# A change to a kernel

A Trainium2 kernel in raw Bass. Each change is traced through the code before it is run; then its result is given, and at the end why.

## The inputs

The reference program's inputs, by name, type and shape:

~~~text
x: float32 [8, 64, 1024]
ctx_2048: float32 [8, 1601, 1024]
mask_BxSx4224_bf0: bool [8, 64, 2112]
L0_xattn_wq: float32 [1024, 1024]
L0_xattn_wk: float32 [1024, 1024]
L0_xattn_wv: float32 [1024, 1024]
L0_xattn_wo: float32 [1024, 1024]
L0_attn_w_qkv: float32 [3072, 1024]
L0_attn_w_out: float32 [1024, 1024]
L0_ffn_Wg: float32 [8, 1024, 1024]
L0_ffn_Wu: float32 [8, 1024, 1024]
L0_ffn_Wd: float32 [8, 1024, 1024]
L0_ffn_Wr: float32 [1024, 8]
L0_ffn_temperature: float32 [1]
~~~

## The kernel

This version passes the check below. Parts that the changes do not touch are left out, as marked.

~~~python
import concourse.bass as bass
from concourse import mybir
from contextlib import ExitStack
F32 = mybir.dt.float32
F32R = mybir.dt.float32r
BF16 = mybir.dt.bfloat16
I32 = mybir.dt.int32
ALU = mybir.AluOpType
ACT = mybir.ActivationFunctionType
AX = mybir.AxisListType
P = 128
B, QL, D, KV = 8, 64, 1024, 1601
C = D // P
TOK = B * QL
TT = TOK // P
H, DH = 16, 64
NE, F = 8, 1024
HALF = 512
UNIT = 2048
RING = 4
AHEAD = RING - 1
# ... lines 22 to 27 left out
U_Q, U_K, U_V = 0, 4, 8
U_KEYS0 = 12
PER_BATCH = 14
U_WO = U_KEYS0 + B * PER_BATCH
U_QKV = U_WO + 4
U_WOUT = U_QKV + 12
U_FFN = U_WOUT + 4
PER_EXPERT = 12
W_FFN = U_FFN - B * PER_BATCH
O_LN1 = 0
# ... lines 38 to 48 stand in the diff
assert NT * P == CAP and 2 * CAP == TOK
ROPE = 3 * DH
LIST = 5
# ... lines 52 to 57 left out
def released():
    silent, table = 0, []
    def unit(sem, value):
        nonlocal silent
        if sem is None:
            silent += 1
            sem, value = "unit_used", silent
        table.append((sem, value))
    def projection(base, groups):
# ... lines 67 to 72 stand in the diff
    for s in range(B + 1):
        if s < B:
            for u in range(7):
                unit(*(("s_ready", 4 * s + (u + 1) // 2 + (u == 6)) if u % 2 or u == 6 else (None, 0)))
# ... lines 77 to 85 stand in the diff
        for g in range(2):
            unit(None, 0)
            unit("y_ready", 4 * e + 2 * (g + 1))
    return table
class Steps:
    def __init__(self, engine, sem):
        self.engine, self.sem, self.n, self.k, self.i, self.per = engine, sem, 0, 0, 0, 0
    def done(self, ins):
        ins.then_inc(self.sem, 1)
        self.k += 1
    def wait(self):
        self.engine.wait_ge(self.sem, self.n + self.k + self.per * self.i)
    def loop(self, i, per):
        self.n, self.k, self.i, self.per = self.n + self.k, 0, i, per
    def end(self, turns):
        assert self.k == self.per, (self.k, self.per)
        self.n, self.k, self.i, self.per = self.n + self.per * turns, 0, 0, 0
def perceiver_block(nc, x_d, ctx_d, keys_d, tail_d, w_d, wr_d, temp_d, ident_d, rope_d, route_d, count_d, out_d):
    with ExitStack() as ctx:
        def sb(name, shape, dt=F32):
            return ctx.enter_context(nc.sbuf_tensor(name, shape, dt))
        def sem(name):
            return ctx.enter_context(nc.semaphore(name))
        new_k_d = nc.dram_tensor("new_keys_t", (P, C, TOK), F32).ap()
        x_mid_d = nc.dram_tensor("x_mid", (P, TT * D), F32).ap()
        new_v_d = nc.dram_tensor("new_values", (TOK, D), F32).ap()
        x_norm_d = nc.dram_tensor("x_norm", (TOK, D), F32).ap()
        ps = ctx.enter_context(nc.psum_tensor("ps", [P, 8, HALF], F32))
        raw = sb("raw", [P, RING, UNIT])
        hi = sb("hi", [P, RING, UNIT], F32R)
        lo = sb("lo", [P, RING, UNIT], F32R)
        xq = sb("xq", [P, (B + 1) * C * QL])
        act_hi = sb("act_hi", [P, C, TOK], F32R)
        act_lo = sb("act_lo", [P, C, TOK], F32R)
        ident = sb("ident", [P, P])
        ident = ident[:, :]
        wr_hi = sb("wr_hi", [P, C, NE], F32R)
        wr_lo = sb("wr_lo", [P, C, NE], F32R)
        eps = sb("eps", [P, 1])
        stats = sb("stats", [P, TT, 2, 6])
        mv = sb("mv", [P, TT, 2])
        std = sb("std", [P, TT])
        rstd = sb("rstd", [P, TT])
        small = sb("small", [P, 15, TT * NE])
        item_w = sb("item_w", [P, TT, ITEMS])
        item_slot = sb("item_slot", [P, TT, ITEMS])
        meta = sb("meta", [P, 1 + NE], I32)
        x = xq[:, 0:TT * D].rearrange("p (t d) -> p t d", t=TT)
        q = xq[:, :].rearrange("p (b c n) -> p b c n", b=B + 1, c=C)
# ... lines 135 to 141 stand in the diff
        landed = [sem(f"landed{s}") for s in range(RING)]
        new_landed = sem("new_landed")
        hi_done = sem("hi_done")
        lo_done = sem("lo_done")
        unit_used = sem("unit_used")
        out_ready = sem("out_ready")
        evacuated = sem("evacuated")
        dve_step = sem("dve_step")
        eps_set = sem("eps_set")
        stats_ready = sem("stats_ready")
# ... lines 152 to 157 stand in the diff
        s_ready = sem("s_ready")
        lorow_ready = sem("lorow_ready")
        s_evac = sem("s_evac")
# ... lines 161 to 171 left out
        ot_split = sem("ot_split")
        tq_ready = sem("tq_ready")
        tq_evac = sem("tq_evac")
        hs_ready = sem("hs_ready")
        hs_used = sem("hs_used")
# ... lines 177 to 180 left out
        hpt_evac = sem("hpt_evac")
        ho_ready = sem("ho_ready")
        ho_hi = sem("ho_hi")
        ho_split = sem("ho_split")
# ... lines 185 to 192 stand in the diff
        edist_ready = sem("edist_ready")
        silu_done = sem("silu_done")
        rope_loaded = sem("rope_loaded")
# ... lines 196 to 217 left out
        with ExitStack() as phase:
# ... lines 219 to 226 left out
            cols = pb("cols", [QL, 4, 2])
# ... lines 228 to 231 left out
            temp = small[:, 14, 31:32]
# ... lines 233 to 243 left out
        with ExitStack() as phase:
            with ExitStack() as early:
                def eb(name, shape, dt=F32):
                    return early.enter_context(nc.sbuf_tensor(name, shape, dt))
                rows = eb("rows", [P, NT, D])
# ... lines 249 to 263 left out
            route_c = pb("route_c", [P, ROUTE])
            places = route_c[:, 0:CAP]
            expert_ids = route_c[:, CAP:CAP + NE]
# ... lines 267 to 273 stand in the diff
            if n == 2 and t >= 2:
                return qkt[:, :, :].rearrange("p (s c) n -> p s (c n)", s=2)[:, t - 2, :]
            return (xn1 if n == 0 else xn2)[:, t % 2, :]
# ... lines 277 to 283 left out
        def _(sp):
            def load(k, src, per=0, i=0, dst=None):
                if k >= RING:
                    sp.wait_ge(lo_done, k - RING + 1 + per * i)
                sp.dma_start(raw[:, k % RING, :] if dst is None else dst, src).then_inc(landed[k % RING], 16)
# ... lines 289 to 336 left out
        def _(pool):
            for f in range(C):
                pool.wait_ge(evacuated, O_QK + C + f + 1)
                pool.dma_start(new_k_d[:, f, :], kvs[:, f % 2, :]).then_inc(kv_stored[f % 2], 16)
            for n in range(8):
                g, t = n // TT, n % TT
                pool.wait_ge(evacuated, O_V + n + 1)
                pool.dma_start(new_v_d[t * P:(t + 1) * P, g * HALF:(g + 1) * HALF],
                               kvs[:, n % 2, :]).then_inc(kv_stored[n % 2], 16)
            pool.wait_ge(q_split, B + 1)
            pool.wait_ge(o_ready, B)
            pool.dma_start(x[:, :, :], x_d.rearrange("(t p) d -> p t d", p=P)).then_inc(x_reloaded, 16)
            pool.wait_ge(ot_split, B)
# ... lines 350 to 358 stand in the diff
            for t in range(TT):
                pool.wait_ge(xn_ready, 2 * TT + t + 1)
                pool.dma_start(x_norm_d[t * P:(t + 1) * P, :], xn_rows(2, t)).then_inc(x_norm_stored, 16)
# ... lines 362 to 388 left out
            with pool.If(more > 0):
                with pool.Fori(0, more) as j:
                    gather(j + NE)
                    scatter(j + NE)
                    pool.wait_ge(scattered, 64 * j + (64 * (NE + 1) + 16))
# ... lines 394 to 400 stand in the diff
                return buf[:, k % RING, 0:C * (KTAIL + QL)]
            if kind == VALUE_LAST:
                return buf[0:KREM, k % RING, :]
# ... lines 404 to 407 left out
        def _(act):
            def split(k, per=0, i=0, kind=None, used=None):
                act.wait_ge(landed[k % RING], 16 * (per // RING) * i + 16 * (k // RING + 1))
                if kind:
                    b2 = (k - U_KEYS0 - 6) // 7
                    act.wait_ge(new_landed, 16 * (b2 + 1) + 16 * (per // 7) * i)
                if used:
                    act.wait_ge(*used)
                elif k >= RING:
                    name, value = free[k - RING + per]
# ... lines 418 to 440 stand in the diff
                split(k + AHEAD)
            def q_hi(s, b, i=0):
                if s >= 2:
                    act.wait_ge(s_ready, 4 * (s - 1) + 8 * i)
                act.activation(qs[:, s % 2, :, 0:QL], q[:, b, :, :], ACT.Copy).then_inc(q_hi_done, 1)
            def score_rows(s, j, i=0):
# ... lines 447 to 449 left out
                if n >= 2:
                    act.wait_ge(s_evac, n - 1 + 8 * i)
                act.activation(lorow[:, j % 2, 0:w], ps[QL:P, j, 0:w], ACT.Copy).then_inc(lorow_ready, 1)
# ... lines 453 to 456 left out
            def ot_hi(s, b, i=0):
                act.wait_ge(ot_ready, s + 1 + 2 * i)
                act.activation(act_hi[:, :, bass.ds(b * QL, QL)], ps[:, 6, :].rearrange("p (c n) -> p c n", c=C),
                               ACT.Copy).then_inc(ot_hi_done, 1)
            def step(s, i=0, loop=False, nxt=True):
                per = 2 * PER_BATCH if loop else 0
                k0 = U_KEYS0 + 7 + PER_BATCH * s
                for pos in range(0 if nxt else 7, PER_BATCH):
# ... lines 465 to 475 left out
                    if pos == (4 if nxt else 7):
                        if not nxt:
                            ot_hi(s - 1, s - 1)
                        for h, (a, e) in enumerate(((0, 8), (8, NCH))):
                            act.wait_ge(pt_ready, 2 * s + h + 1 + 4 * i)
                            act.activation(pt[:, a:e, 0:QL],
                                           ps[:, 4 + h, 0:(e - a) * QL].rearrange("p (k n) -> p k n", n=QL),
                                           ACT.Copy).then_inc(pt_hi_done, 1)
# ... lines 484 to 487 left out
                    if pos == 13:
                        act.wait_ge(o_ready, s + 1 + 2 * i)
                        act.activation(olo[:, :], ps[QL:P, 6:8, :].rearrange("p a n -> p (a n)"),
                                       ACT.Copy).then_inc(olo_ready, 1)
                if not nxt:
                    split(k + AHEAD)
            act.wait_ge(evacuated, O_QK + C)
# ... lines 495 to 501 left out
            step(0)
            with act.Fori(0, 3) as i:
# ... lines 504 to 549 stand in the diff
            act.activation(small[:, 5, :], small[:, 4, :], ACT.Exp, scale=-1.0 / 0.1).then_inc(edist_ready, 1)
            act.activation(small[:, 6, :], small[:, 4, :], ACT.Exp, scale=-1.0 / 0.3).then_inc(edist_ready, 1)
            def turned_hi(e):
                for b in range(4):
                    act.wait_ge(rows_turned, 4 * e + (b + 1))
                    act.activation(xg[:, 2 * b:2 * b + 2, 0:CAP],
                                   ps[:, TURN_BANK + b, :].rearrange("p (c n) -> p c n", c=2),
                                   ACT.Copy).then_inc(xg_hi, 1)
# ... lines 558 to 587 left out
        def _(dve):
            steps = Steps(dve, dve_step)
            def split(k, per=0, i=0, kind=None):
# ... lines 591 to 632 stand in the diff
            dve.memset(q[:, B, :, :], 0.0)
            for k in range(U_Q, U_V):
                split(k + AHEAD)
                for j in range(2):
                    f = 2 * k + j
                    dve.wait_ge(out_ready, O_QK + f + 1)
                    if f < C:
                        dve.tensor_copy(q[:, 0:B, f, :], ps[:, f % 4, :].rearrange("p (b n) -> p b n", b=B))\
                           .then_inc(evacuated, 1)
                    else:
                        if f >= C + 2:
                            dve.wait_ge(kv_stored[f % 2], 16 * ((f - C) // 2))
                        dve.tensor_copy(kvs[:, f % 2, :], ps[:, f % 4, :]).then_inc(evacuated, 1)
            for k in range(U_V, U_KEYS0):
                split(k + AHEAD)
                g, half = (k - U_V) // 2, (k - U_V) % 2
                if half:
                    for t in range(TT):
                        n = g * TT + t
                        dve.wait_ge(out_ready, O_V + n + 1)
# ... lines 653 to 677 left out
            def step(s, i=0, loop=False, nxt=True):
                per = 2 * PER_BATCH if loop else 0
                k0 = U_KEYS0 + 7 + PER_BATCH * s
                for pos in range(0 if nxt else 7, PER_BATCH):
# ... lines 682 to 704 left out
                    if pos == 13:
# ... lines 706 to 710 left out
                        steps.wait()
                        dve.tensor_scalar(O[:, :], O[:, :], rinv[:, s % 2:s % 2 + 1], None,
                                          ALU.mult).then_inc(o_norm, 1)
# ... lines 714 to 725 left out
            with dve.Fori(0, 3) as i:
                steps.loop(i, 4)
                step(1, i, True)
# ... lines 729 to 758 stand in the diff
                steps.done(dve.tensor_tensor(a.rearrange("p (h d) -> p h d", d=DH),
                                             ps[:, bank, :].rearrange("p (h d) -> p h d", d=DH), cos8, ALU.mult))
                pw = ps[:, bank, :].rearrange("p (h n w) -> p h n w", n=DH // 2, w=2)
                bw = b.rearrange("p (h n w) -> p h n w", n=DH // 2, w=2)
                for w in range(2):
                    steps.done(dve.tensor_tensor(bw[:, :, :, w], pw[:, :, :, 1 - w],
# ... lines 765 to 791 stand in the diff
                steps.done(dve.tensor_reduce(hmx, s3, AX.X, ALU.max))
                steps.wait()
                dve.tensor_tensor(s3, s3, hmx.unsqueeze(2).to_broadcast([P, H, DH]),
                                  ALU.subtract).then_inc(hs_shifted, 1)
            def heads_norm(t):
                s3 = sc[:, t % 2, :].rearrange("p (h n) -> p h n", n=DH)
                dve.wait_ge(hs_exp, t + 1)
                steps.done(dve.tensor_reduce(hsum, s3, AX.X, ALU.add))
                steps.wait()
                steps.done(dve.reciprocal(hinv, hsum))
                steps.wait()
                dve.tensor_tensor(s3, s3, hinv.unsqueeze(2).to_broadcast([P, H, DH]),
                                  ALU.mult).then_inc(hp_ready, 1)
# ... lines 805 to 821 stand in the diff
                return small[:, j, :].rearrange("p (t e) -> p t e", e=NE)
            def dep(ins):
                steps.done(ins)
                steps.wait()
# ... lines 826 to 833 stand in the diff
            dep(dve.tensor_scalar(sm(7), sm(3), LOWER, None, ALU.is_ge))
            dep(dve.scalar_tensor_tensor(out=sm(7), in0=sm(3), scalar=UPPER, in1=sm(7),
                                         op0=ALU.is_le, op1=ALU.mult))
            dep(dve.tensor_scalar(sm(8), sm(3), -1.0, CENTER, ALU.mult, ALU.add))
            dep(dve.tensor_scalar(sm(9), sm(3), CENTER, None, ALU.subtract))
            dve.tensor_tensor(sm(4), sm(8), sm(9), ALU.max).then_inc(dist_ready, 1)
# ... lines 840 to 988 left out
        def _(pe):
            def unit_ready(k, per=0, i=0):
                pe.wait_ge(lo_done, k + 1 + per * i)
            def three(out, a_hi, a_lo, b_hi, b_lo, first, last):
# ... lines 993 to 1010 stand in the diff
                    wait(j)
                    for c in range(C):
                        at = slice(j * D + c * P, j * D + (c + 1) * P)
                        ins = three(ps[:, out(j), :], hi[:, k % RING, at], lo[:, k % RING, at],
                                    act_hi[:, c, :], act_lo[:, c, :], c == 0, c == C - 1)
                    yield ins
            def projection(u0, base, first_bank=4, per=0, i=0, out_per=0, before=lambda half, t: None):
                for g in range(2):
                    bank = (first_bank + 4 * g) % 8
                    for half in range(2):
                        k = u0 + 2 * g + half
                        ins = None
                        unit_ready(k, per, i)
                        for t in range(TT):
                            if g == 0:
                                before(half, t)
                            if half == 0:
                                pe.wait_ge(evacuated, base + 4 * g + t - 7 + out_per * i)
                            for c in range(4):
                                cc = 4 * half + c
                                rows = slice(t * P, (t + 1) * P)
                                cols = slice(c * HALF, (c + 1) * HALF)
                                ins = three(ps[:, bank + t, :], act_hi[:, cc, rows], act_lo[:, cc, rows],
                                            hi[:, k % RING, cols], lo[:, k % RING, cols], cc == 0, cc == C - 1)
                            if half == 1:
# ... lines 1036 to 1050 stand in the diff
                j = u // 2
                if u == 0:
                    pe.wait_ge(q_split, s + 1 + 2 * i)
                if u % 2 == 0:
                    if s == 0:
                        pe.wait_ge(evacuated, O_V + 4 + j + 1)
                    else:
                        pe.wait_ge(s_evac, 4 * (s - 1) + j + 1 + 8 * i)
# ... lines 1059 to 1061 left out
                for c in range(n):
                    cc = 4 * (u % 2) + c
# ... lines 1064 to 1079 left out
            def step(s, i=0, loop=False, nxt=True):
# ... lines 1081 to 1101 left out
                for u in range(7):
                    k = k0 + u + (7 if nxt else 0)
                    if u == 0:
                        pe.wait_ge(pt_split, 2 * s + 1 + 4 * i)
                        if s > 0:
                            pe.wait_ge(o_evac, s + 2 * i)
                            pe.wait_ge(ot_split, s + 2 * i)
# ... lines 1109 to 1124 left out
                score_block(0, u)
            step(0)
            with pe.Fori(0, 3) as i:
# ... lines 1128 to 1208 stand in the diff
            for t in range(TT):
                ins = pe.matmul(ps[:, 1, 0:NE], ones, member[:, t, :], start=(t == 0), stop=(t == TT - 1))
            ins.then_inc(counts_ready, 1)
# ... lines 1212 to 1234 left out
            def item(e, u0, first, more):
# ... lines 1236 to 1258 left out
                for g in range(2):
                    for half in range(2):
# ... lines 1261 to 1268 left out
                        for n in range(NT):
                            for c in range(4):
                                cc = 4 * half + c
                                rows_of = slice(n * P, (n + 1) * P)
                                cols = slice(c * HALF, (c + 1) * HALF)
# ... lines 1274 to 1351 left out
~~~

## The check

Each version is built for the chip and then run in the instruction-level simulator with its race detector on. The run must end, and the outputs must be finite and agree with the reference within bounds. A version can fail by a data race, a semaphore race, a deadlock, NaN or inf, wrong values, a read of memory that it has not written, or a refusal by the build. The simulator fills memory that was never written with NaN and refuses most reads of bytes that still belong to an earlier tile.

## Change 1, to the kernel above

~~~diff
--- before.py
+++ after.py
@@ -38,11 +38,9 @@
 O_QK = O_LN1 + 8
 O_V = O_QK + 16
 O_WO = O_V + 8
-O_LN2 = O_WO + 8
-O_QKV = O_LN2 + 8
+O_QKV = O_WO + 8
 O_WOUT = O_QKV + 24
-O_LN3 = O_WOUT + 8
-O_FFN = O_LN3 + 8
+E_WOUT = O_WOUT - 8
 CAP = 256
 NT = CAP // P
 ITEMS = 2 * NE
@@ -67,6 +65,10 @@
         for g in range(groups):
             unit(None, 0)
             unit("out_ready", base + 4 * (g + 1))
+    def by_tile(base):
+        for g in range(2):
+            for half in range(2):
+                unit("out_ready", base + 4 * (g + 1))
     for k in range(8):
         unit("out_ready", O_QK + 2 * (k + 1))
     projection(O_V, 2)
@@ -77,9 +79,10 @@
         if s > 0:
             for u in range(7):
                 unit(*(("o_ready", s) if u == 6 else (None, 0)))
-    projection(O_WO, 2)
-    projection(O_QKV, 6)
-    projection(O_WOUT, 2)
+    by_tile(O_WO)
+    projection(O_QKV, 4)
+    by_tile(O_QKV + 16)
+    by_tile(O_WOUT)
     for e in range(NE):
         for f in range(8):
             unit("gu_ready", 8 * e + f + 1)
@@ -135,7 +138,7 @@
         x_loaded = [sem(f"x_loaded{t}") for t in range(TT)]
         x_reloaded = sem("x_reloaded")
         x_mid_stored = sem("x_mid_stored")
-        x_mid_loaded = sem("x_mid_loaded")
+        x_mid_loaded = [sem(f"x_mid_loaded{t}") for t in range(TT)]
         ident_loaded = sem("ident_loaded")
         router_loaded = sem("router_loaded")
         temp_loaded = sem("temp_loaded")
@@ -152,6 +155,9 @@
         std_ready = sem("std_ready")
         xn_ready = sem("xn_ready")
         ln_hi = sem("ln_hi")
+        ln_turned = sem("ln_turned")
+        ln_lo = sem("ln_lo")
+        v_copied = sem("v_copied")
         kv_stored = [sem(f"kv_stored{s}") for s in range(2)]
         q_hi_done = sem("q_hi_done")
         q_split = sem("q_split")
@@ -185,8 +191,6 @@
         wr_hi_done = sem("wr_hi_done")
         wr_split = sem("wr_split")
         logits_ready = sem("logits_ready")
-        logits_out = sem("logits_out")
-        logits_turned = sem("logits_turned")
         z_ready = sem("z_ready")
         ez_ready = sem("ez_ready")
         dist_ready = sem("dist_ready")
@@ -267,7 +271,6 @@
             earlier_expert = route_c[:, CAP + NE:CAP + NE + NE * NE]
             token_id, token_p, token_t = (route_c[:, CAP + NE + NE * NE + j * TT:CAP + NE + NE * NE + (j + 1) * TT]
                                           for j in range(3))
-        logits_t = xq[0:NE, TT * D:TT * D + TOK]
         silu = xq[:, TT * D:TT * D + 2 * CAP].rearrange("p (s n) -> p s n", s=2)
         xg = act_hi
         def xn_rows(n, t):
@@ -350,9 +353,10 @@
             pool.dma_start(rope_c[:, :], rope_d).then_inc(rope_loaded, 16)
             pool.wait_ge(xn_ready, 2 * TT)
             pool.dma_start(x_mid_d, xq[:, 0:TT * D]).then_inc(x_mid_stored, 16)
-            pool.wait_ge(ho_ready, TT)
             pool.wait_ge(x_mid_stored, 16)
-            pool.dma_start(xq[:, 0:TT * D], x_mid_d).then_inc(x_mid_loaded, 16)
+            for t in range(TT):
+                pool.wait_ge(ho_ready, t + 1)
+                pool.dma_start(x[:, t, :], x_mid_d[:, t * D:(t + 1) * D]).then_inc(x_mid_loaded[t], 16)
             pool.wait_ge(ho_split, TT)
             pool.dma_start(route_c[:, :], route_d).then_inc(route_loaded, 16)
             pool.dma_start(count_c[:, :], count_d).then_inc(count_loaded, 16)
@@ -394,7 +398,10 @@
         TURN_BANK = 2
         LIST_BANK = 5
         Y_BANK = (6, 2)
-        LN_BANK = (4, 0, 4)
+        LN_BANK = 4
+        LOGITS_BANK = 3
+        TQ_BANK, S_BANK, HO_BANK = 2, 6, 4
+        P_BANK = (6, 6, 2, 6)
         KEY_LAST, VALUE_LAST = "keys", "values"
         def part(buf, k, kind):
             if kind == KEY_LAST:
@@ -418,23 +425,29 @@
                     grows = free[k - RING + 2 * per][1] - value
                     act.wait_ge(release[name], grows * i + (value - grows) if per else value)
                 act.activation(part(hi, k, kind), part(raw, k, kind), ACT.Copy).then_inc(hi_done, 1)
-            def norm(n, base, after=lambda t: None):
+            def deviation(n, t):
+                act.wait_ge(stats_ready, TT * n + t + 1)
+                act.activation(std[:, t:t + 1], mv[:, t, 1:2], ACT.Sqrt, bias=eps[:, 0:1]).then_inc(std_ready, 1)
+            def transposed_hi(n, t):
+                for h in range(2):
+                    j = 2 * t + h
+                    act.wait_ge(ln_turned, 2 * TT * n + j + 1)
+                    act.activation(act_hi[:, 4 * h:4 * h + 4, t * P:(t + 1) * P],
+                                   ps[:, LN_BANK + j % 4, :].rearrange("p (c n) -> p c n", c=4),
+                                   ACT.Copy).then_inc(ln_hi, 1)
+            def norm(n):
                 for t in range(TT):
-                    act.wait_ge(stats_ready, TT * n + t + 1)
-                    act.activation(std[:, t:t + 1], mv[:, t, 1:2], ACT.Sqrt, bias=eps[:, 0:1]).then_inc(std_ready, 1)
-                for j in range(2 * TT):
-                    t, h = j // 2, j % 2
-                    act.wait_ge(out_ready, base + j + 1)
-                    act.activation(act_hi[:, 4 * h:4 * h + 4, t * P:(t + 1) * P],
-                                   ps[:, LN_BANK[n] + j % 4, :].rearrange("p (c n) -> p c n", c=4),
-                                   ACT.Copy).then_inc(ln_hi, 1)
-                    if h:
-                        after(t)
-            def first_units(t):
+                    if t > 0:
+                        transposed_hi(n, t - 1)
+                    deviation(n, t)
+                transposed_hi(n, TT - 1)
+            act.wait_ge(eps_set, 1)
+            for t in range(TT):
+                deviation(0, t)
+            for t in range(TT):
+                transposed_hi(0, t)
                 if t > 0:
                     split(t - 1)
-            act.wait_ge(eps_set, 1)
-            norm(0, O_LN1, first_units)
             act.wait_ge(router_loaded, 16)
             act.activation(wr_hi[:, :, :], wr_raw[:, :, :], ACT.Copy).then_inc(wr_hi_done, 1)
             for k in range(U_Q, U_KEYS0):
@@ -504,46 +517,75 @@
                 step(1, i, True)
                 step(2, i, True)
             step(7, nxt=False)
+            split(U_WO + 3)
             ot_hi(7, 7)
-            for k in range(U_WO, U_QKV):
-                split(k + AHEAD)
-            norm(1, O_LN2)
-            with act.Fori(0, 3) as i:
-                for k in range(RING):
-                    split(U_QKV + k + AHEAD, RING, i)
+            split(U_QKV)
+            split(U_QKV + 1)
+            norm(1)
+            for k in range(U_QKV + 2, U_QKV + 12):
+                split(k)
+            def v_copy(n):
+                act.wait_ge(out_ready, O_QKV + 16 + n + 1)
+                if n == 0:
+                    act.wait_ge(x_mid_stored, 16)
+                g, t = n // TT, n % TT
+                act.activation(v[:, t, g * HALF:(g + 1) * HALF], ps[:, n % 2, :], ACT.Copy).then_inc(v_copied, 1)
             def heads_t(t):
                 for w in range(2):
                     act.wait_ge(tq_ready, 2 * t + w + 1)
                     act.activation(qkt[:, C * w:C * (w + 1), :].rearrange("p c n -> p (c n)"),
-                                   ps[:, 2 * w:2 * w + 2, :].rearrange("p a n -> p (a n)"),
+                                   ps[:, TQ_BANK + 2 * w:TQ_BANK + 2 * w + 2, :].rearrange("p a n -> p (a n)"),
                                    ACT.Copy).then_inc(tq_evac, 1)
             def heads_exp(t):
                 act.wait_ge(hs_shifted, t + 1)
                 act.activation(sc[:, t % 2, :], sc[:, t % 2, :], ACT.Exp).then_inc(hs_exp, 1)
-            act.activation(small[:, 14, 30:31], eps[:, :], ACT.Exp)
-            heads_t(0)
-            heads_t(1)
-            heads_exp(0)
-            for t in range(TT):
+            def heads_p(t):
                 act.wait_ge(hpt_ready, t + 1)
                 for a in range(2):
                     for b in range(2):
                         heads_a = pth[b * QL:(b + 1) * QL, :, :].rearrange("p (m a) n -> p m a n", a=2)[:, :, a, :]
-                        act.activation(heads_a, ps[a * QL:(a + 1) * QL, 0:2, :].rearrange("p k (j n) -> p (k j) n", n=P)
+                        act.activation(heads_a, ps[a * QL:(a + 1) * QL, P_BANK[t]:P_BANK[t] + 2, :]
+                                       .rearrange("p k (j n) -> p (k j) n", n=P)
                                        [:, :, b * QL:(b + 1) * QL], ACT.Copy).then_inc(hpt_evac, 1)
-                if t + 1 < TT:
-                    heads_exp(t + 1)
+            def heads_hi(t):
                 act.wait_ge(ho_ready, t + 1)
                 act.activation(act_hi[:, :, t * P:(t + 1) * P].rearrange("p c (b n) -> p b c n", b=2),
-                               ps[:, 6:8, :].rearrange("p b (c n) -> p b c n", c=C), ACT.Copy).then_inc(ho_hi, 1)
-                if t + 2 < TT:
-                    heads_t(t + 2)
-            for k in range(U_WOUT, U_FFN):
-                split(k + AHEAD)
-            norm(2, O_LN3)
+                               ps[:, HO_BANK:HO_BANK + 2, :].rearrange("p b (c n) -> p b c n", c=C),
+                               ACT.Copy).then_inc(ho_hi, 1)
+            act.activation(small[:, 14, 30:31], eps[:, :], ACT.Exp)
+            v_copy(0)
+            heads_t(0)
+            v_copy(1)
+            heads_exp(0)
+            v_copy(2)
+            heads_t(1)
+            v_copy(3)
+            split(U_WOUT)
+            split(U_WOUT + 1)
+            heads_exp(1)
+            v_copy(4)
+            heads_t(2)
+            heads_p(0)
+            v_copy(5)
+            heads_hi(0)
+            heads_exp(2)
+            v_copy(6)
+            heads_t(3)
+            heads_p(1)
+            v_copy(7)
+            heads_hi(1)
+            heads_p(2)
+            heads_exp(3)
+            split(U_WOUT + 2)
+            heads_hi(2)
+            heads_p(3)
+            split(U_WOUT + 3)
+            heads_hi(3)
+            split(U_FFN)
+            split(U_FFN + 1)
+            norm(2)
+            split(U_FFN + 2)
             act.activation(small[:, 14, 29:30], eps[:, :], ACT.Exp).then_inc(y_done, 1)
-            act.wait_ge(logits_ready, 1)
-            act.activation(logits_t, ps[0:NE, 0, 0:TOK], ACT.Copy).then_inc(logits_out, 1)
             act.wait_ge(z_ready, 1)
             act.activation(small[:, 1, :], small[:, 0, :], ACT.Exp, scale=-1.0).then_inc(ez_ready, 1)
             act.wait_ge(dist_ready, 1)
@@ -591,42 +633,38 @@
                 dve.wait_ge(hi_done, k + 1 + per * i)
                 dve.tensor_tensor(part(lo, k, kind), part(raw, k, kind), part(hi, k, kind),
                                   ALU.subtract).then_inc(lo_done, 1)
-            def norm(n, base, rows, after=lambda t: None):
-                def normalise(t):
-                    dve.wait_ge(std_ready, TT * n + t + 1)
-                    steps.done(dve.reciprocal(rstd[:, t:t + 1], std[:, t:t + 1]))
-                    steps.wait()
-                    if t >= 2 and n < 2:
-                        dve.wait_ge(out_ready, base + 2 * (t - 2) + 2)
-                    dve.tensor_scalar(xn_rows(n, t), x[:, t, :], mv[:, t, 0:1], rstd[:, t:t + 1],
-                                      ALU.subtract, ALU.mult).then_inc(xn_ready, 1)
-                def transposed_lo(t):
-                    for h in range(2):
-                        j = 2 * t + h
-                        to = (slice(None), slice(4 * h, 4 * h + 4), slice(t * P, (t + 1) * P))
-                        dve.wait_ge(ln_hi, 2 * TT * n + j + 1)
-                        dve.tensor_tensor(act_lo[to], ps[:, LN_BANK[n] + j % 4, :].rearrange("p (c n) -> p c n", c=4),
-                                          act_hi[to], ALU.subtract).then_inc(evacuated, 1)
-                for t in range(TT):
-                    rows(t)
-                    for h in range(2):
-                        steps.done(dve.bn_stats(stats[:, t, h, :], x[:, t, h * HALF:(h + 1) * HALF]))
-                    steps.wait()
-                    dve.bn_aggr(mv[:, t, :], stats[:, t, :, :].rearrange("p h n -> p (h n)")).then_inc(stats_ready, 1)
-                    if t in (1, 2) or (n == 2 and t == 3):
-                        normalise(t - 1)
-                if n == 2:
-                    normalise(3)
-                for t in range(TT):
-                    transposed_lo(t)
-                    if n < 2 and t < 2:
-                        normalise(2 + t)
-                    after(t)
+            def moments(t):
+                for h in range(2):
+                    steps.done(dve.bn_stats(stats[:, t, h, :], x[:, t, h * HALF:(h + 1) * HALF]))
+                steps.wait()
+                dve.bn_aggr(mv[:, t, :], stats[:, t, :, :].rearrange("p h n -> p (h n)")).then_inc(stats_ready, 1)
+            def normalise(n, t):
+                dve.wait_ge(std_ready, TT * n + t + 1)
+                steps.done(dve.reciprocal(rstd[:, t:t + 1], std[:, t:t + 1]))
+                steps.wait()
+                if t >= 2 and n < 2:
+                    dve.wait_ge(ln_turned, 2 * TT * n + 2 * (t - 2) + 2)
+                dve.tensor_scalar(xn_rows(n, t), x[:, t, :], mv[:, t, 0:1], rstd[:, t:t + 1],
+                                  ALU.subtract, ALU.mult).then_inc(xn_ready, 1)
+            def transposed_lo(n, t):
+                for h in range(2):
+                    j = 2 * t + h
+                    to = (slice(None), slice(4 * h, 4 * h + 4), slice(t * P, (t + 1) * P))
+                    dve.wait_ge(ln_hi, 2 * TT * n + j + 1)
+                    dve.tensor_tensor(act_lo[to], ps[:, LN_BANK + j % 4, :].rearrange("p (c n) -> p c n", c=4),
+                                      act_hi[to], ALU.subtract).then_inc(ln_lo, 1)
             dve.memset(eps[:, :], EPS).then_inc(eps_set, 1)
-            def first_units(t):
+            for t in range(TT):
+                dve.wait_ge(x_loaded[t], 16)
+                moments(t)
+                if t in (1, 2):
+                    normalise(0, t - 1)
+            for t in range(TT):
+                transposed_lo(0, t)
+                if t < 2:
+                    normalise(0, 2 + t)
                 if t > 0:
                     split(t - 1)
-            norm(0, O_LN1, lambda t: dve.wait_ge(x_loaded[t], 16), first_units)
             dve.wait_ge(wr_hi_done, 1)
             dve.tensor_tensor(wr_lo[:, :, :], wr_raw[:, :, :], wr_hi[:, :, :], ALU.subtract).then_inc(wr_split, 1)
             dve.wait_ge(xn_ready, TT)
@@ -729,30 +767,34 @@
                 step(2, i, True)
                 steps.end(3)
             step(7, nxt=False)
+            split(U_WO + 3)
             ot_lo(7, 7)
-            def residual(u0, base, first_bank, n, ln_base):
-                def add(g, t):
-                    dve.wait_ge(out_ready, base + g * TT + t + 1)
-                    to = x[:, t, g * HALF:(g + 1) * HALF]
-                    dve.tensor_tensor(to, ps[:, (first_bank + 4 * g) % 8 + t, :], to, ALU.add).then_inc(evacuated, 1)
-                def rows(t):
-                    add(1, t)
+            def add(base, out, bank, g, t):
+                dve.wait_ge(out_ready, out + g * TT + t + 1)
+                to = x[:, t, g * HALF:(g + 1) * HALF]
+                dve.tensor_tensor(to, ps[:, bank, :], to, ALU.add).then_inc(evacuated, 1)
+            def add_and_norm(n, base, out, bank):
+                for t in range(TT):
+                    add(base, out, bank(t), 1, t)
                     dve.wait_ge(evacuated, base + TT + t + 1)
-                for k in range(4):
-                    split(u0 + k + AHEAD)
-                    if k == 1:
-                        for t in range(TT):
-                            add(0, t)
-                norm(n, ln_base, rows)
+                    moments(t)
+                    if t > 0:
+                        transposed_lo(n, t - 1)
+                    normalise(n, t)
+                transposed_lo(n, TT - 1)
             dve.wait_ge(x_reloaded, 16)
-            residual(U_WO, O_WO, 0, 1, O_LN2)
+            for t in range(TT):
+                add(O_WO, O_WO, t, 0, t)
+            split(U_QKV)
+            split(U_QKV + 1)
+            add_and_norm(1, O_WO, O_WO, lambda t: t)
             dve.wait_ge(rope_loaded, 16)
             dve.wait_ge(xn_ready, 2 * TT)
             cos8 = cos_t.unsqueeze(1).to_broadcast([P, 8, DH])
             sin4 = sin_t.rearrange("p (n w) -> p n w", w=2)
             def rope(g, t, i):
                 n = 4 * g + t
-                bank = 4 * (1 - g) + t
+                bank = 4 * g + t
                 dve.wait_ge(out_ready, O_QKV + n + 1 + 8 * i)
                 dve.wait_ge(evacuated, O_QKV + n - 1 + 8 * i)
                 a, b = rope_a[:, t % 2, :], rope_b[:, t % 2, :]
@@ -765,27 +807,18 @@
                                                  sin4[:, :, w].unsqueeze(1).to_broadcast([P, 8, DH // 2]), ALU.mult))
                 steps.wait()
                 dve.tensor_tensor(qk[:, t, bass.ds(i * D + g * HALF, HALF)], a, b, ALU.add).then_inc(evacuated, 1)
-            with dve.Fori(0, 2) as i:
-                steps.loop(i, 24)
+            split(U_QKV + 2)
+            for i in range(2):
                 for k in range(4):
-                    split(U_QKV + k + AHEAD, RING, i)
+                    split(U_QKV + 4 * i + k + AHEAD)
                     if k % 2:
                         for t in range(TT):
                             rope(k // 2, t, i)
-                steps.end(2)
-            dve.wait_ge(x_mid_stored, 16)
-            for k in range(4):
-                split(U_QKV + 8 + k + AHEAD)
-                if k % 2:
-                    g = k // 2
-                    for t in range(TT):
-                        dve.wait_ge(out_ready, O_QKV + 16 + 4 * g + t + 1)
-                        dve.tensor_copy(v[:, t, g * HALF:(g + 1) * HALF], ps[:, 4 * (1 - g) + t, :])\
-                           .then_inc(evacuated, 1)
+            split(U_QKV + 11)
             def heads_scores(t):
                 dve.wait_ge(hs_ready, t + 1)
                 s3 = sc[:, t % 2, :].rearrange("p (h n) -> p h n", n=DH)
-                dve.scalar_tensor_tensor(out=s3, in0=ps[:, 4:6, :].rearrange("p a (c n) -> p (a c) n", n=DH),
+                dve.scalar_tensor_tensor(out=s3, in0=ps[:, S_BANK:S_BANK + 2, :].rearrange("p a (c n) -> p (a c) n", n=DH),
                                          scalar=HEAD_SCALE, in1=mask_t.unsqueeze(1).to_broadcast([P, H, DH]),
                                          op0=ALU.mult, op1=ALU.add).then_inc(hs_used, 1)
                 dve.wait_ge(hs_used, t + 1)
@@ -805,17 +838,36 @@
             def heads_out(t):
                 dve.wait_ge(ho_hi, t + 1)
                 to = [a[:, :, t * P:(t + 1) * P].rearrange("p c (b n) -> p b c n", b=2) for a in (act_lo, act_hi)]
-                dve.tensor_tensor(to[0], ps[:, 6:8, :].rearrange("p b (c n) -> p b c n", c=C), to[1],
+                dve.tensor_tensor(to[0], ps[:, HO_BANK:HO_BANK + 2, :].rearrange("p b (c n) -> p b c n", c=C), to[1],
                                   ALU.subtract).then_inc(ho_split, 1)
+            def add_out(g, t):
+                if g == 0:
+                    dve.wait_ge(x_mid_loaded[t], 16)
+                add(E_WOUT, O_WOUT, t % 2, g, t)
             heads_scores(0)
             heads_norm(0)
-            for t in range(TT):
-                if t + 1 < TT:
-                    heads_scores(t + 1)
-                    heads_norm(t + 1)
-                heads_out(t)
-            dve.wait_ge(x_mid_loaded, 16)
-            residual(U_WOUT, O_WOUT, 4, 2, O_LN3)
+            heads_scores(1)
+            heads_norm(1)
+            split(U_WOUT)
+            split(U_WOUT + 1)
+            heads_scores(2)
+            heads_out(0)
+            heads_norm(2)
+            heads_scores(3)
+            heads_out(1)
+            heads_norm(3)
+            split(U_WOUT + 2)
+            add_out(0, 0)
+            heads_out(2)
+            split(U_WOUT + 3)
+            add_out(0, 1)
+            heads_out(3)
+            add_out(0, 2)
+            add_out(0, 3)
+            split(U_FFN)
+            split(U_FFN + 1)
+            add_and_norm(2, E_WOUT, O_WOUT, lambda t: t % 2)
+            split(U_FFN + 2)
             def sm(j):
                 return small[:, j, :]
             def sm3(j):
@@ -826,8 +878,8 @@
             dve.wait_ge(route_loaded, 16)
             dve.wait_ge(temp_loaded, 16)
             dep(dve.reciprocal(temp, temp))
-            dve.wait_ge(logits_turned, 1)
-            dve.tensor_scalar(sm(0), ps[:, 1, 0:TT * NE], temp, None, ALU.mult).then_inc(z_ready, 1)
+            dve.wait_ge(logits_ready, 1)
+            dve.tensor_scalar(sm(0), ps[:, LOGITS_BANK, 0:TT * NE], temp, None, ALU.mult).then_inc(z_ready, 1)
             dve.wait_ge(ez_ready, 1)
             dep(dve.tensor_scalar(sm(2), sm(1), 1.0, None, ALU.add))
             dep(dve.reciprocal(sm(3), sm(2)))
@@ -993,18 +1045,18 @@
                 pe.matmul(out, a_hi, b_hi, start=first, stop=False)
                 pe.matmul(out, a_hi, b_lo, start=False, stop=False)
                 return pe.matmul(out, a_lo, b_hi, start=False, stop=last)
-            def norm(n, base, t):
+            def norm(n, t):
                 if n == 0 and t == 0:
                     pe.wait_ge(ident_loaded, 16)
                 pe.wait_ge(xn_ready, TT * n + t + 1)
                 for h in range(2):
                     j = 2 * t + h
-                    if j >= 4 or n > 0:
-                        pe.wait_ge(evacuated, base + j - 3 if j >= 4 else base - TT)
+                    if j >= 4:
+                        pe.wait_ge(ln_lo, 2 * TT * n + j - 3)
                     for c in range(4):
-                        ins = pe.transpose(ps[:, LN_BANK[n] + j % 4, c * P:(c + 1) * P],
+                        ins = pe.transpose(ps[:, LN_BANK + j % 4, c * P:(c + 1) * P],
                                            xn_rows(n, t)[:, (4 * h + c) * P:(4 * h + c + 1) * P], ident)
-                    ins.then_inc(out_ready, 1)
+                    ins.then_inc(ln_turned, 1)
             def stationary_unit(k, out, wait, per=0, i=0):
                 unit_ready(k, per, i)
                 for j in range(2):
@@ -1036,15 +1088,26 @@
                                 ins.then_inc(out_ready, 1)
                         if half == 0:
                             ins.then_inc(unit_used, 1)
+            def chunk(u0, out, g, t, bank):
+                for half in range(2):
+                    k = u0 + 2 * g + half
+                    unit_ready(k)
+                    for c in range(4):
+                        cc = 4 * half + c
+                        rows = slice(t * P, (t + 1) * P)
+                        cols = slice(c * HALF, (c + 1) * HALF)
+                        ins = three(ps[:, bank, :], act_hi[:, cc, rows], act_lo[:, cc, rows],
+                                    hi[:, k % RING, cols], lo[:, k % RING, cols], cc == 0, cc == C - 1)
+                ins.then_inc(out_ready, 1)
             for t in range(TT):
-                norm(0, O_LN1, t)
-            pe.wait_ge(evacuated, O_LN1 + 2 * TT)
-            with pe.Fori(0, 2) as i:
-                for k in range(RING):
-                    def bank_free(j):
-                        pe.wait_ge(evacuated, O_QK + 2 * k + j - 3 + 8 * i)
-                    for j, ins in enumerate(stationary_unit(k, lambda j: (2 * k + j) % 4, bank_free, RING, i)):
-                        ins.then_inc(out_ready, 1)
+                norm(0, t)
+            pe.wait_ge(ln_lo, 2 * TT)
+            for k in range(2 * RING):
+                def bank_free(j):
+                    if 2 * k + j >= 4:
+                        pe.wait_ge(evacuated, O_QK + 2 * k + j - 3)
+                for j, ins in enumerate(stationary_unit(k, lambda j: (2 * k + j) % 4, bank_free)):
+                    ins.then_inc(out_ready, 1)
             projection(U_V, O_V)
             def score_block(s, u, i=0, per=0):
                 k = U_KEYS0 + u if s == 0 else U_KEYS0 + 7 + PER_BATCH * (s - 1) + u
@@ -1128,81 +1191,141 @@
                 step(1, i, True)
                 step(2, i, True)
             step(7, nxt=False)
-            def before_wo(half, t):
-                if half == 0 and t == 0:
-                    pe.wait_ge(ot_split, B - 2)
-                    pe.wait_ge(s_evac, 4 * B)
-                elif half == 0 and t == 2:
+            pe.wait_ge(ot_split, B - 2)
+            pe.wait_ge(s_evac, 4 * B)
+            for t in range(TT):
+                if t == 2:
                     turn_o(7)
-                elif half == 0 and t == 3:
+                elif t == 3:
                     pe.wait_ge(ot_split, B)
-            projection(U_WO, O_WO, 0, before=before_wo)
+                chunk(U_WO, O_WO, 0, t, t)
+            for t in range(TT):
+                pe.wait_ge(evacuated, O_WO + t + 1)
+                chunk(U_WO, O_WO, 1, t, t)
+                if t > 0:
+                    norm(1, t - 1)
             def before_qkv(half, t):
-                pe.wait_ge(evacuated, O_LN2 + 2 * t + half + 1)
-                if half == 0 and t < 2:
-                    norm(1, O_LN2, t + 2)
-            norm(1, O_LN2, 0)
-            norm(1, O_LN2, 1)
-            projection(U_QKV, O_QKV, before=before_qkv)
-            with pe.Fori(1, 3) as i:
-                projection(U_QKV, O_QKV, 4, RING, i, 8)
-            pe.wait_ge(evacuated, O_QKV + 24)
-            def heads_front(t):
+                if half == 0 and t == 2:
+                    norm(1, 3)
+                pe.wait_ge(ln_lo, 2 * TT + 2 * t + half + 1)
+            projection(U_QKV, O_QKV, 0, before=before_qkv)
+            projection(U_QKV + 4, O_QKV + 8, 0)
+            def heads_t(t):
+                if t == 0:
+                    pe.wait_ge(evacuated, O_QKV + 14)
+                elif t == 2:
+                    pe.wait_ge(evacuated, O_QKV + 15)
+                elif t == 3:
+                    pe.wait_ge(ho_split, 1)
                 for w in range(2):
                     for c in range(C):
-                        ins = pe.transpose(ps[:, 2 * w + c // 4, (c % 4) * P:(c % 4 + 1) * P],
+                        ins = pe.transpose(ps[:, TQ_BANK + 2 * w + c // 4, (c % 4) * P:(c % 4 + 1) * P],
                                            qk[:, t, w * D + c * P:w * D + (c + 1) * P], ident)
                     ins.then_inc(tq_ready, 1)
+            def heads_s(t):
                 pe.wait_ge(tq_evac, 2 * t + 2)
-                if t >= 1:
+                if t == 0:
+                    pe.wait_ge(evacuated, O_QKV + 16)
+                else:
                     pe.wait_ge(hs_used, t)
+                if t >= 2:
+                    pe.wait_ge(hpt_evac, 4 * (t - 1))
                 for r in range(2):
                     for c in range(C):
                         for b in range(2):
-                            ins = pe.matmul(ps[b * QL:(b + 1) * QL, 4 + r, c * DH:(c + 1) * DH],
+                            ins = pe.matmul(ps[b * QL:(b + 1) * QL, S_BANK + r, c * DH:(c + 1) * DH],
                                             qkt[r * DH:(r + 1) * DH, c, b * QL:(b + 1) * QL],
                                             qkt[r * DH:(r + 1) * DH, C + c, b * QL:(b + 1) * QL],
                                             start=True, stop=True)
                 ins.then_inc(hs_ready, 1)
-            def heads_back(t):
+            def heads_p(t):
                 pe.wait_ge(hp_ready, t + 1)
+                if t == 2:
+                    pe.wait_ge(tq_evac, 7)
+                else:
+                    pe.wait_ge(hs_used, min(t + 2, TT))
                 for m in range(H // 2):
-                    ins = pe.transpose(ps[:, m // 4, (m % 4) * P:(m % 4 + 1) * P],
+                    ins = pe.transpose(ps[:, P_BANK[t] + m // 4, (m % 4) * P:(m % 4 + 1) * P],
                                        sc[:, t % 2, m * P:(m + 1) * P], ident)
                 ins.then_inc(hpt_ready, 1)
+            def heads_o(t):
                 pe.wait_ge(hpt_evac, 4 * (t + 1))
+                pe.wait_ge(v_copied, TT + t + 1)
+                if t < 2:
+                    pe.wait_ge(tq_evac, 6 + 2 * t)
                 if t >= 1:
                     pe.wait_ge(ho_split, t)
                 for c in range(C):
                     for b in range(2):
                         for r in range(2):
                             h = 2 * c + r
-                            ins = pe.matmul(ps[r * DH:(r + 1) * DH, 6 + b, c * QL:(c + 1) * QL],
+                            ins = pe.matmul(ps[r * DH:(r + 1) * DH, HO_BANK + b, c * QL:(c + 1) * QL],
                                             v[b * QL:(b + 1) * QL, t, h * DH:(h + 1) * DH],
                                             pth[b * QL:(b + 1) * QL, r * C + c, :], start=True, stop=True)
                 ins.then_inc(ho_ready, 1)
-            heads_front(0)
-            for t in range(TT):
-                if t + 1 < TT:
-                    heads_front(t + 1)
-                heads_back(t)
-            pe.wait_ge(ho_split, TT)
-            projection(U_WOUT, O_WOUT)
-            for t in range(TT):
-                norm(2, O_LN3, t)
+            def v_chunk(n):
+                if n < 2:
+                    pe.wait_ge(evacuated, O_QKV + 8 + n + 1)
+                else:
+                    pe.wait_ge(v_copied, n - 1)
+                chunk(U_QKV + 8, O_QKV + 16, n // TT, n % TT, n % 2)
+            def w_chunk(n):
+                if n < TT:
+                    pe.wait_ge(ho_split, n + 1)
+                if n < 2:
+                    pe.wait_ge(v_copied, 2 * TT - 1 + n)
+                else:
+                    pe.wait_ge(evacuated, E_WOUT + n - 1)
+                chunk(U_WOUT, O_WOUT, n // TT, n % TT, n % 2)
+            def logits(t):
+                pe.wait_ge(ln_lo, 4 * TT + 2 * t + 2)
+                rows = slice(t * P, (t + 1) * P)
+                for c in range(C):
+                    ins = three(ps[:, LOGITS_BANK, t * NE:(t + 1) * NE], act_hi[:, c, rows], act_lo[:, c, rows],
+                                wr_hi[:, c, :], wr_lo[:, c, :], c == 0, c == C - 1)
+                if t == TT - 1:
+                    ins.then_inc(logits_ready, 1)
+            v_chunk(0)
+            heads_t(0)
+            v_chunk(1)
+            heads_s(0)
+            v_chunk(2)
+            heads_t(1)
+            v_chunk(3)
+            heads_s(1)
+            v_chunk(4)
+            heads_t(2)
+            heads_p(0)
+            v_chunk(5)
+            heads_s(2)
+            heads_o(0)
+            v_chunk(6)
+            heads_t(3)
+            heads_p(1)
+            v_chunk(7)
+            heads_s(3)
+            heads_o(1)
+            heads_p(2)
+            w_chunk(0)
+            heads_o(2)
+            heads_p(3)
+            w_chunk(1)
+            heads_o(3)
+            w_chunk(2)
+            w_chunk(3)
             pe.wait_ge(wr_split, 1)
-            for n in range(2):
-                pe.wait_ge(evacuated, O_LN3 + TT * (n + 1))
-                cols = slice(n * (TOK // 2), (n + 1) * (TOK // 2))
-                for c in range(C):
-                    ins = three(ps[0:NE, 0, cols], wr_hi[:, c, :], wr_lo[:, c, :], act_hi[:, c, cols],
-                                act_lo[:, c, cols], c == 0, c == C - 1)
-            ins.then_inc(logits_ready, 1)
-            pe.wait_ge(logits_out, 1)
-            for t in range(TT):
-                ins = pe.matmul(ps[:, 1, t * NE:(t + 1) * NE], logits_t[:, t * P:(t + 1) * P], ident[0:NE, 0:NE],
-                                start=True, stop=True)
-            ins.then_inc(logits_turned, 1)
+            w_chunk(4)
+            w_chunk(5)
+            norm(2, 0)
+            w_chunk(6)
+            norm(2, 1)
+            logits(0)
+            w_chunk(7)
+            norm(2, 2)
+            logits(1)
+            norm(2, 3)
+            logits(2)
+            logits(3)
             pe.wait_ge(member_ready, 1)
             pe.wait_ge(count_loaded, 16)
             member = small[:, 0, :].rearrange("p (t e) -> p t e", e=NE)
~~~

### Trace

1. Hunks in order.
- Constants: `O_LN2` and `O_LN3` go, `O_QKV = O_WO + 8`, `E_WOUT = O_WOUT - 8`. The first line of the hunk, `O_QK = O_LN1 + 8`, is context and stays.
- `released()`: `by_tile` for WO, the last four QKV units and WOUT.
- Semaphores: `x_mid_loaded` becomes four; `ln_turned`, `ln_lo`, `v_copied` are new; `logits_out`, `logits_turned` go, and `logits_t` with them.
- Pool: x_mid is reloaded tile by tile after `ho_ready`.
- Banks: `LN_BANK = 4`, `LOGITS_BANK = 3`, `TQ_BANK, S_BANK, HO_BANK = 2, 6, 4`, `P_BANK`.
- Activation: `norm` becomes `deviation` and `transposed_hi` on `ln_turned`; v is copied here; heads are interleaved.
- Vector: `moments`, `normalise`, `transposed_lo` (increments `ln_lo`), `add`, `add_and_norm`; rope bank is `4 * g + t`; its loop is unrolled.
- PE: `norm` increments `ln_turned`; `chunk` is new; the QK loop is unrolled; heads, v and WOUT chunks are interleaved; the router is direct.

2. Constants by number. `O_LN1 = 0` is printed and lies outside every hunk, so `O_QK = 8`, `O_V = 24`, `O_WO = 32`, `O_QKV = 40`, `O_WOUT = 64`, `E_WOUT = 56`. The removed LN2 and LN3 bases match two layer norms that stop counting on `out_ready` and `evacuated`. The first layer norm still has its eight places in the numbering. Step 5 needs that fact.

3. First layer norm, activation and vector. Vector: `moments(0)`, `moments(1)`, `normalise(0, 0)`, `moments(2)`, `normalise(0, 1)`, `moments(3)`. `normalise(0, 0)` waits `std_ready >= 1`, which `deviation(0, 0)` gives after `stats_ready >= 1`. Activation runs four deviations first; the fourth needs `stats_ready >= 4`, which depends only on deviations 0 and 1. Then `transposed_hi(0, 0)` waits `ln_turned >= 1`. No circular wait appears here.

4. First layer norm, PE. `norm(0, 0)` waits `xn_ready >= 1` and turns j = 0, 1 into banks 4, 5; `norm(0, 1)` fills 6, 7. For j = 4 the wait is `ln_lo >= 1`, for j = 7 `ln_lo >= 4`. `normalise(0, 2)` overwrites the slot of tile 0 after `ln_turned >= 2`, and `xn_ready` 3 then lets PE turn it. On the last tile `ln_lo` reaches 8 and `pe.wait_ge(ln_lo, 2 * TT)` passes. After this phase `ln_turned = 8` and `ln_lo = 8`. The old `ins.then_inc(out_ready, 1)` and old `.then_inc(evacuated, 1)` of this phase are both gone, so `out_ready = 0` and `evacuated = 0`.

5. QK projection: do the thresholds follow those zeros? PE runs `for k in range(2 * RING)` with
`if 2 * k + j >= 4: pe.wait_ge(evacuated, O_QK + 2 * k + j - 3)`.
Trips k = 0 and 1 have 2k + j = 0 to 3, with no bank wait. Four increments follow, `out_ready = 4`. At k = 2, j = 0 the wait is `evacuated >= 8 + 4 - 3 = 9`.
Vector, at k = 0, f = 0, after `split(3)`, runs `dve.wait_ge(out_ready, O_QK + f + 1)`, which is `out_ready >= 9`. The first `evacuated` increment of the kernel now stands behind that wait. `out_ready` is 4 and `evacuated` is 0: PE waits for vector and vector waits for PE.

6. Could some other increment make up the missing eight? Before the change, f = 0 waited for 9 and exactly eight came from the LN1 transposes plus one from QK. Left-out lines are unchanged by the diff, and an extra source of eight there would have made the old wait meet early. The `out_ready` producers shown are `norm` (now moved), the QK loop, `projection` and now `chunk`; the later ones come after the blocked wait on the same PE stream. For `evacuated` the printed vector code before f = 0 has none left.

7. Could the ring be the limit earlier or release PE another way? Units 0 to 2 are split in the first layer norm (`split(t - 1)` for t = 1..3), unit 3 in the loop by both engines. Unit 4 needs `free[0]`, made by `unit("out_ready", O_QK + 2 * (k + 1))` = 10, so activation also stops, at `out_ready` 4. PE therefore needs unit 2 only, already split, and stops at its bank wait. Pool waits `evacuated >= O_QK + C + 1 = 17`. All of them hang.

8. Does a race or bad read precede the stop? PE writes banks 0 to 3 in QK while the layer norm used 4 to 7, and `ln_lo >= 8` covers all reads of those. `act_lo` is complete by the same count; `act_hi` is ordered through `ln_hi` and then `ln_lo`. The `xn` slots were checked in step 4. `rstd`, `std` and `mv` use separate columns for each tile, and `steps.wait()` stands between reciprocal and its use; the Trainium skill's page on VectorE perf modes says that DRAIN gives no read-after-write safety. Nothing fails earlier.

9. Could the build refuse first? `by_tile` yields four units per call, so WO 4, QKV 8 + 4, WOUT 4 keep the table length. Router operands: stationary `act_hi` is 128 columns, moving `wr_hi` 8, output partitions 128 by 8 columns in bank 3, legal sizes. Semaphores change from the list by +3 for `x_mid_loaded`, +3 new, -2. No removed name is used in printed lines.

10. Later places, briefly. `E_WOUT = O_WOUT - 8` correctly accounts for the eight v copies that go to `v_copied`: `evacuated` after rope is `O_QKV + 16 = 56`. Rope in bank `4 * g + t` matches `projection(..., 0)`, banks 0 to 3 then 4 to 7. `w_chunk(2)` waits `E_WOUT + 1` for bank 0. `logits` uses bank 3 after all `tq_evac`: `heads_p(2)` used banks 2 and 3, and `hpt_evac` 12 is passed in `heads_o(2)`. These are consistent in relative terms, yet every one rests on the base that is 8 too high from `O_QK` on.

11. Weighing. The base `O_QK = 8` counts eight increments that no longer arrive on either `out_ready` or `evacuated`. The result holds on every schedule: vector stops at `out_ready >= 9` with 4, PE at `evacuated >= 9` with 0. The forecast is a deadlock at the start of the QK projection.

Verdict before the run: it deadlocks (chance of passing: 3 in 100).

### Result

The version deadlocked.

~~~text
DeadlockException: Deadlock detected!
simulate(): machine quiescent with 53 timeline(s) still parked — deadlock:
  core 0 I-1081: parked on SemWait { wait: SyncWait { sync_type: semaphore, id: 121, ant_name: Some("out_ready"), wait_mode: sem_ge_imm, wait_value: Some(10), wait_reg: None }, receive_overhead_ns: 8 }
  core 0 I-2106: parked on SemWait { wait: SyncWait { sync_type: semaphore, id: 121, ant_name: Some("out_ready"), wait_mode: sem_ge_imm, wait_value: Some(9), wait_reg: None }, receive_overhead_ns: 7 }
[cut]
~~~

## Trying a fix

Step 5 found this: the wait for 9 is vector's `O_QK + f + 1` at f = 0, and the 10 matches activation's `free[0]` in step 7. The message is cut after these two. `O_QK` must drop the eight counts moved to `ln_turned` and `ln_lo`.

~~~diff
--- before.py
+++ after.py
@@ -36,5 +36,5 @@
 W_FFN = U_FFN - B * PER_BATCH
 O_LN1 = 0
-O_QK = O_LN1 + 8
+O_QK = O_LN1
 O_V = O_QK + 16
 O_WO = O_V + 8
~~~

With `O_QK = 0`, vector waits for `out_ready` 1, PE at k = 2 for `evacuated` 1, and unit 4 for `out_ready` 2, all reachable. Every later base is derived from `O_QK` and falls by eight with it; `E_WOUT` still allows for the v copies. The interleaved heads and WOUT chunks have not yet run, and left-out lines could hold an order that the early stop hid. Their printed counts agree, so passing is likely. Chance of passing: 85 in 100.

The patched version passed the check.

The pass confirms that the base was the fault and that the interleaved order behind the early stop holds in the simulator; no chip ran the patched version. The patch cures the deadlock: each wait again counts increments that arrive. It adds no order and gives up no overlap and no part of the change. `O_LN1` remains, although it no longer numbers a phase. The pass tests the hunks together, none alone.

## Why change 1 failed

The rule, from the code, is that a wait for at least a count passes only if that many increments can arrive before the waiting engine goes on. To guard an access, the threshold must also count as far as the increment that it stands for. Before the change the first layer norm's eight increments on each counter filled the places that `O_QK` reserves. The unmet waits are in the program itself, so a chip would hang too (not run).

The trace in hindsight. The forecast was right, and step 5 decided it. Two statements in step 10 are false. "`evacuated` after rope is `O_QKV + 16 = 56`": the increments sum to 16 + 8 + 8 + 16 = 48. "every one rests on the base that is 8 too high": the `logits` check rests on `hpt_evac` 12, which has no base. Step 6 relied on unchanged left-out lines adding no increments; the result agrees. The first result does not settle step 10's later ordering; the pass of the patched version shows that the simulator accepts it.

To carry over. When increments leave a shared counting semaphore, recount from zero every base constant that reserved places for them, including the first phase's own, and compare the first wait on each side of each producer and consumer pair.
